# A change to a kernel

A Trainium2 kernel in raw Bass for eight cores. Each change is traced through the code before it is run; then its result is given, and at the end why.

## The inputs

From the reference program:

~~~python
kernel_name = 'mk_cond_resid_d2_seqx_r2_c8b920'
_drawn_inputs = setup_inputs
def setup_inputs(seed: int=0):
    np.random.seed(seed)
    _w = jnp.asarray
    def _rec_inputs():
        import jax
        import jax.numpy as jnp
        _rk = jax.random.key(seed)
        x = 7.22e-05 + 1 * jax.random.normal(jax.random.fold_in(_rk, 1), (8, 512, 1024), jnp.float32)
        _lenS = 512 - jax.random.randint(jax.random.fold_in(_rk, 7), (8,), 0, max(1, 512 // 4) + 1, jnp.int32)
        _lenS2 = 512 - jax.random.randint(jax.random.fold_in(_rk, 8), (8,), 0, max(1, 512 // 4) + 1, jnp.int32)
        cond_2048 = jax.random.bernoulli(jax.random.fold_in(_rk, 11), 0.5063, (8, 1024)).astype(jnp.float32)
        return (x, cond_2048)
    x, cond_2048 = _rec_inputs()
    def _L0_cond_setup():
        import jax, jax.numpy as jnp
        import numpy as np
        NH = 8
        NEG = -1e+30
        key = jax.random.key(seed)
        k1, k2, k3, k4 = jax.random.split(key, 4)
        B, D, T = (4, 512, 1024)
        x = jax.random.normal(k1, (B, D, T), dtype=jnp.float32)
        mask = jax.random.randint(k2, (B, T), 0, 2).astype(jnp.float32)
        lim = float(np.sqrt(6.0 / (D + D)))
        Wq = jax.random.uniform(k3, (D, D), dtype=jnp.float32, minval=-lim, maxval=lim)
        Wo = jax.random.uniform(k4, (D, D), dtype=jnp.float32, minval=-lim, maxval=lim)
        return {'x': x, 'mask': mask, 'Wq': Wq, 'Wo': Wo}
    _L0_cond_all = _L0_cond_setup()
    _L0_cond_in = {k: v for k, v in _L0_cond_all.items() if k in ('Wq', 'Wo')}
    del _L0_cond_all
    def _L1_cond_setup():
        import jax, jax.numpy as jnp
        import numpy as np
        key = jax.random.key(seed)
        k1, k2 = jax.random.split(key)
        B, T, C, K = (4, 2048, 1024, 4)
        x = jax.random.normal(k1, (B, T, C), dtype=jnp.float32)
        w = jax.random.normal(k2, (K, 1, C), dtype=jnp.float32) * 0.1
        return {'x': x, 'w': w}
    _L1_cond_all = _L1_cond_setup()
    _L1_cond_in = {k: v for k, v in _L1_cond_all.items() if k in ()}
    del _L1_cond_all
    return {'x': x, 'cond_2048': cond_2048, 'L0_cond_Wq': _L0_cond_in['Wq'], 'L0_cond_Wo': _L0_cond_in['Wo']}
def setup_inputs(seed=0):
    import zlib
    import numpy as np
    out = dict(_drawn_inputs(seed))
    spreads = {}
    factors = {}
    for name, (base, spread) in spreads.items():
        noise = np.random.default_rng([zlib.crc32(name.encode()), seed]).standard_normal(out[name].shape)
        drawn = base * np.exp(spread * noise) if base else spread * noise
        out[name] = jnp.asarray(drawn.astype(out[name].dtype))
    for name, factor in factors.items():
        out[name] = (out[name] * factor).astype(out[name].dtype)
    return out
~~~

## The kernel

This version passes the check below. Parts that the changes do not touch are left out, as marked.

~~~python
from contextlib import ExitStack
import concourse.bass as bass
from concourse import mybir
F32, F32R, F16, I32 = mybir.dt.float32, mybir.dt.float32r, mybir.dt.float16, mybir.dt.int32
ALU, ACT, AX = mybir.AluOpType, mybir.ActivationFunctionType, mybir.AxisListType
CORES, D, T, HEADS, TAPS = 8, 512, 1024, 8, 8
P = 128
DK = D // HEADS
DC = D // P
PAIRS = HEADS // 2
TT = T // P
SCALE = DK ** -0.5
NEG = -1e30
PAD = TAPS - 1
ROW = PAD + D + TAPS
BANK = 512
SHORT = 576
NT = 5
UNITS = NT * PAIRS
WIDE, HALF = NT * P, SHORT // 2
VALUE_TILES = (0, 1, 2), (3, 4)
X_PAIR, O_BANK, N_BANK, FIFTH = 4, 6, 7, BANK - P
KINDS = "T", "Q", "V", "S", "PA", "PV", "X", "R", "O", "W", "C", "F", "MEAN", "MB"
BIG = 3e38
# ... lines 25 to 38 stand in the diff
MADE_BY = 5 * (0,) + (2, 3, 4, 5, 6, 7, 8, 9, 10, 11, 12) + 4 * (12,)
STORES = 0, 7, 5, 6, 1, 2, 3, 4
GROUPS = (0, 1), (1, 3), (3, 5), (5, TT)
FOUND_BANKS = 3, 1, 3, 1
WARM = 2, 2, 3, 2
# ... lines 44 to 50 left out
S0, S1, X0, X1, O, N = SLOTS = range(6)
class Memory:
    pass
class Plan:
# ... lines 55 to 57 left out
        self.nq = max(b - a for a, b in blocks)
# ... lines 59 to 61 left out
        self.use, self.count, self.turn = {}, [0] * len(SLOTS), 0
        for i in range(nt):
            self._add(("T", i), (S0, S1, X0, X1)[i % 4])
        for key in self.opening():
# ... lines 66 to 69 left out
        self.beside = self._beside()
# ... lines 71 to 93 left out
    def _add(self, key, slot=None):
        if key[0] in ("DEN", "RB", "MB"):
# ... lines 96 to 106 left out
    def pieces(self, u):
        heads = [(0, 1)] if u < 2 else [(0,), (1,)]
# ... lines 109 to 113 left out
    def opening(self):
        maxima, following = ([("M", u, piece) for piece in self.pieces(u)] for u in range(2))
# ... lines 116 to 121 left out
    def _beside(self):
        nt, units = self.nt, range(len(self.units))
        beside = {(u, i, late): [] for u in units for i in range(nt) for late in range(2)}
# ... lines 125 to 142 left out
        before = [(at - 1, nt - 1, 1)] if at > 0 else []
# ... lines 144 to 174 left out
def wait(eng, sem, value):
    if value > 0:
        eng.wait_ge(sem, value)
# ... lines 178 to 210 left out
def setup_pool(nc, pool, m):
# ... lines 212 to 222 left out
    nc.gpsimd.memset(m.xg[:, :, 0:PAD], 0.0).then_inc(m.shapes_ready, 1)
# ... lines 224 to 226 left out
def setup_sync(nc, sp, m):
    sp.dma_start(m.mask[:], m.maskT).then_inc(m.mask_in, 16)
    sp.dma_start(m.wq_t[:], m.wqT.rearrange("(c p) n -> p c n", p=P)).then_inc(m.wq_in, 16)
    sp.wait_ge(m.rows_in[SHORT // P], 16)
# ... lines 231 to 240 left out
        last = nc.tensor.matmul(m.mean_sums[:, c:c + 1], m.mean_row[:, c * P:(c + 1) * P], m.ones[:, 0:1],
                                start=True, stop=True)
# ... lines 243 to 258 left out
        last = nc.tensor.matmul(pos[:, j + 1:TT + 1], m.ones_h[:], m.mask_wide[:, j:j + 1].to_broadcast([P, TT - j]),
                                start=False, stop=True, skip_group_check=True)
# ... lines 261 to 267 left out
def setup_scalar(nc, act, m):
    act.wait_ge(m.shapes_ready, 2)
    nc.scalar.activation(m.ident_r[:], m.ident[:], ACT.Copy).then_inc(m.ident_ready, 1)
    act.wait_ge(m.wq_in, 16)
    nc.scalar.activation(m.wq_hi[:], m.wq_t[:], ACT.Copy).then_inc(m.wq_high, 1)
def setup_vector(nc, dve, m, r):
    pos = m.banks[7]
    def ranges():
# ... lines 276 to 280 left out
        nc.vector.tensor_scalar(m.tail[:], m.token_f[:], m.at_least_one[:], NEG, ALU.is_ge,
                                ALU.mult).then_inc(m.ranges_ready, 1)
    nc.vector.memset(m.mask_wide[:, TT:TT + 1], 0.0)
    nc.vector.memset(f32(r.q_parts[:, :, :, SHORT:WIDE]), 0.0).then_inc(m.blanked, 1)
# ... lines 285 to 295 left out
    nc.vector.scalar_tensor_tensor(m.from_end[:], m.mask[:], -1.0, m.from_end[:], ALU.add,
                                   ALU.mult).then_inc(m.mirrored, 1)
# ... lines 298 to 306 left out
    take_indices(nc, dve, m, 0, m.banks[FOUND_BANKS[0]]).then_inc(m.indices, 1)
    for group in range(1, len(GROUPS) - 1):
        choose(nc, dve, m, group)
        take_indices(nc, dve, m, group, m.banks[FOUND_BANKS[group]]).then_inc(m.indices, 1)
def sum_rows(nc, pool, m, tiles):
    for j in tiles:
# ... lines 313 to 315 left out
        if j:
            total = m.xg[:, 0, PAD:PAD + D] if j == 1 else m.mean_row[:]
            nc.gpsimd.tensor_tensor(m.mean_row[:], total, m.xg[:, j, PAD:PAD + D], ALU.add).then_inc(m.rows_summed, 1)
# ... lines 319 to 321 left out
        last = nc.gpsimd.tensor_tensor(m.wo_lo[:, c, :], m.wo_t[:, c, :], f32(m.wo_hi[:, c, :]), ALU.subtract)
# ... lines 323 to 328 left out
def path_memory(nc, plan):
    r = Memory()
    nq = plan.nq
    with ExitStack() as ctx:
        def sb(name, shape, dt=F32):
            return ctx.enter_context(nc.sbuf_tensor(f"{name}_general", shape, dt))
# ... lines 335 to 338 left out
        r.prob = sb("prob", [P, plan.n_p, 2, nq])
# ... lines 340 to 345 left out
def tensor_program(nc, pe, m, r, plan):
    nt, half = plan.nt, plan.half
    last_unit = len(plan.units) - 1
    def claim(key):
        wait(pe, m.free[plan.slot(key)], plan.before(key))
        return m.psum[plan.slot(key)]
# ... lines 352 to 377 left out
    def projected(p):
        for a in range(2):
            pe.wait_ge(m.free[plan.slot(("Q", p, a))], plan.after(("Q", p, a)))
# ... lines 381 to 388 left out
    def maxima(u, piece):
        p, (i, a, heads) = plan.units[u][1], piece
        s = claim(("M", u, piece))
        pe.wait_ge(m.q_high, 2 * (p + 1))
        for hh in heads:
            rows = slice(hh * DK, (hh + 1) * DK)
            high = r.q_parts[rows, p, 1, :]
            last = nc.tensor.matmul(s[:, hh, 0:half] if len(heads) > 1 else first_bank(s)[:, 0:half],
                                    high[:, i * P:(i + 1) * P], high[:, a * half:(a + 1) * half], start=True, stop=True)
        filled(last, ("M", u, piece))
# ... lines 399 to 407 left out
    def scores(u, i):
# ... lines 409 to 416 left out
        for n in range(4):
            for hh in range(2):
                rows = slice(hh * DK, (hh + 1) * DK)
# ... lines 420 to 425 left out
    def context(u, i):
        qb, p = plan.units[u]
        nq = plan.blocks[qb][1] - plan.blocks[qb][0]
        if i == 0:
            claim(("O", u))
            pe.wait_ge(m.mean_taken, 1)
            if qb == 0:
                for a in range(2):
                    pe.wait_ge(m.free[plan.slot(("V", p, a))], plan.after(("V", p, a)))
        pe.wait_ge(m.free[plan.slot(("S", u, i))], plan.after(("S", u, i)))
        for hh in range(2):
# ... lines 437 to 449 left out
    def spread(u):
        nq = plan.width(u)
# ... lines 452 to 454 left out
        for i in range(n):
            cols = min(P, nq - i * P)
# ... lines 457 to 461 left out
    def output_rows(j, pairs):
        if pairs[0] == 0:
            claim(("W", j))
        w = bank(("W", j))
        for c in pairs:
            for n, (ct, wo) in enumerate(((r.xt_hi, m.wo_hi), (r.xt_lo, m.wo_hi), (r.xt_hi, m.wo_lo))):
                last = nc.tensor.matmul(w, ct[:, c, j * P:(j + 1) * P], wo[:, c, :],
                                        start=c == 0 and n == 0, stop=c == PAIRS - 1 and n == 2)
        if pairs[-1] == PAIRS - 1:
            filled(last, ("W", j))
# ... lines 472 to 481 left out
    def work(key):
# ... lines 483 to 498 left out
        elif key[0] == "W":
            if key[1] == 0:
                pe.wait_ge(m.ctx_low, PAIRS)
# ... lines 502 to 511 left out
    for key in plan.opening():
# ... lines 513 to 527 left out
    pe.wait_ge(m.ctx_low, last_unit)
# ... lines 529 to 534 left out
    pe.wait_ge(m.ctx_low, last_unit + 1)
    for n, j in enumerate(late):
        output_rows(j, range(PAIRS - 1 if n < 3 else 0, PAIRS))
def scalar_program(nc, act, m, r, plan):
# ... lines 539 to 544 left out
    def high_of_rows(i):
        s = first_bank(ready(("T", i)))
        nc.scalar.activation(r.xt_hi[:, :, i * P:(i + 1) * P], s.rearrange("p (c n) -> p c n", c=DC),
                             ACT.Copy).then_inc(m.t_high, 1)
    def high_of_projection(p, a):
        s = ready(("Q", p, a))
        nc.scalar.activation(r.q_parts[:, p, 1, a * half:(a + 1) * half], s[:, 0:half],
                             ACT.Copy).then_inc(m.q_high, 1)
    def copy_values(p, a):
        s = ready(("V", p, a))
        tiles = plan.value_tiles(a)
        drained(nc.scalar.activation(r.v[:, p, tiles[0] * P:(tiles[-1] + 1) * P], s[:, 0:len(tiles) * P], ACT.Copy),
                ("V", p, a))
    def shift(u, hh):
        s = ready(("SH", u, hh))
        row, n = hh * DK, len(plan.tiles(u)) * P
        if u > 1:
            act.wait_ge(m.full[plan.slot(("S", u - 2, nt - 1))], plan.after(("S", u - 2, nt - 1)))
        drained(nc.scalar.activation(r.shift[row:row + 1, u % 2, 0:n], s[row:row + 1, 0:n], ACT.Copy),
                ("SH", u, hh))
    def probabilities(u, i):
        qb = plan.units[u][0]
        nq = plan.blocks[qb][1] - plan.blocks[qb][0]
        s = ready(("S", u, i))
        step = u * nt + i
        if step >= plan.n_p:
            act.wait_ge(m.contexts, step - plan.n_p + 1)
            act.wait_ge(m.summed, plan.summed(*divmod(step - plan.n_p, nt)))
        drained(nc.scalar.activation(r.prob[:, step % plan.n_p, :, 0:nq], s[:, :, 0:nq], ACT.Exp,
                                     bias=m.tail[:, i:i + 1], scale=SCALE), ("S", u, i))
    def raw_context(u):
        qb = plan.units[u][0]
        nq = plan.blocks[qb][1] - plan.blocks[qb][0]
        act.wait_ge(m.contexts, plan.contexts(u, nt - 1))
        wait(act, m.ctx_low, u - 1)
        nc.scalar.activation(r.raw[:, u % 2, 0:nq], m.psum[O][:, 0:nq], ACT.Copy).then_inc(m.free[O], 1)
    def high_of_context(u):
        qb, p = plan.units[u]
        q0, q1 = plan.blocks[qb]
        act.wait_ge(m.free[N], plan.after(("RB", u)))
        nc.scalar.activation(r.xt_hi[:, p, q0:q1], r.raw[:, u % 2, 0:q1 - q0], ACT.Copy).then_inc(m.ctx_high, 1)
    def mean_values():
        act.wait_ge(m.mean_summed, 1)
        nc.scalar.activation(m.xbar[:], m.mean_sums, ACT.Copy, scale=1.0 / T).then_inc(m.channel_mean, 1)
        act.wait_ge(m.mean_projected, 1)
        nc.scalar.activation(m.mean_hi[:], m.mean_column, ACT.Copy).then_inc(m.mean_high, 1)
    def mean_row():
        s = ready(("MB",))
        drained(nc.scalar.activation(m.mean_row[:], s, ACT.Copy), ("MB",))
    def extra(i):
        if i == 0:
            act.wait_ge(m.wq_low, DC)
            act.wait_ge(m.wo_low, 1)
            act.wait_ge(m.full[N], plan.after(("MB",)))
            act.wait_ge(m.free[N], plan.after(("MB",)))
# ... lines 600 to 621 left out
    nc.scalar.activation(m.wo_hi[:], m.wo_t[:], ACT.Copy).then_inc(m.wo_high, 1)
    for key in plan.opening():
# ... lines 624 to 637 left out
def vector_program(nc, dve, m, r, plan):
# ... lines 639 to 645 left out
    def low_of_rows(i):
        s = first_bank(ready(("T", i)))
        dve.wait_ge(m.t_high, i + 1)
        cols = slice(i * P, (i + 1) * P)
        drained(nc.vector.tensor_tensor(r.xt_lo[:, :, cols], s.rearrange("p (c n) -> p c n", c=DC),
                                        f32(r.xt_hi[:, :, cols]), ALU.subtract), ("T", i))
    def low_of_projection(p, a):
# ... lines 653 to 655 left out
        drained(nc.vector.tensor_tensor(low, s[:, 0:half], f32(high), ALU.subtract), ("Q", p, a))
# ... lines 657 to 659 left out
    def maxima(u, piece):
        i, a, heads = piece
        first = plan.tiles(u)[0]
        s = ready(("M", u, piece))
        s = s[:, :, 0:half] if len(heads) > 1 else first_bank(s)[:, 0:half].rearrange("p (o n) -> p o n", o=1)
        drained(nc.vector.tensor_reduce(r.neg_max[:, u % 2, a, heads[0]:heads[-1] + 1, i - first], s, AX.X,
                                        ALU.max, negate=True), ("M", u, piece))
        if piece == plan.pieces(u)[-1]:
            n = len(plan.tiles(u))
            for done in plan.pieces(u)[-2:]:
                dve.wait_ge(m.free[plan.slot(("M", u, done))], plan.after(("M", u, done)))
            if u > 1:
                for hh in range(2):
                    last = ("SH", u - 2, hh)
                    dve.wait_ge(m.full[plan.slot(last)], plan.after(last))
            nc.vector.tensor_tensor(r.neg_row[:, u % 2, 0:2 * n].rearrange("p (h i) -> p h i", h=2),
                                    r.neg_max[:, u % 2, 0, :, 0:n], r.neg_max[:, u % 2, 1, :, 0:n],
                                    ALU.min).then_inc(m.maxima_taken, 1)
# ... lines 678 to 683 left out
    def normalise(u):
        nq = plan.width(u)
        s = ready(("RB", u))
        dve.wait_ge(m.free[O], plan.after(("O", u)))
        raw = r.raw[:, u % 2, 0:nq]
        drained(nc.vector.tensor_tensor(raw, raw, s[:, 0:nq], ALU.mult), ("RB", u))
    def low_of_context(u):
        qb, p = plan.units[u]
        q0, q1 = plan.blocks[qb]
        dve.wait_ge(m.ctx_high, u + 1)
        nc.vector.tensor_tensor(r.xt_lo[:, p, q0:q1], r.raw[:, u % 2, 0:q1 - q0], f32(r.xt_hi[:, p, q0:q1]),
                                ALU.subtract).then_inc(m.ctx_low, 1)
    def add_attended(j):
        x, w = m.xg[:, j, PAD:PAD + D], first_bank(ready(("W", j)))
        dve.wait_ge(m.extra_added, j + 1)
        drained(nc.vector.scalar_tensor_tensor(x, w, m.valid[:, j:j + 1], x, ALU.mult, ALU.add), ("W", j))
    def conv_step(j, what):
        n = plan.conv_index[j, what]
        x, y = m.xg[:, j, PAD:PAD + D], m.y[:, j, :]
        wait(dve, m.conv, n)
        if what == "add":
            add_attended(j)
        elif what == 0:
            dve.wait_ge(m.free[plan.slot(("W", j))], plan.after(("W", j)))
# ... lines 708 to 710 left out
        else:
            tap = what - 1
            ins = nc.vector.scalar_tensor_tensor(y, m.xg[:, j, tap:tap + D],
# ... lines 714 to 739 left out
    take_indices(nc, dve, m, len(GROUPS) - 1, m.banks[FOUND_BANKS[-1]]).then_inc(m.indices, 1)
# ... lines 741 to 746 left out
    nc.vector.tensor_scalar(m.last_tap[:], m.xg[:, :, ROW - 1], 1.0, None, ALU.add).then_inc(m.taps_ready, 1)
    dve.wait_ge(m.taps_ready, 1)
    for key in plan.opening():
# ... lines 750 to 761 left out
def gpsimd_program(nc, pool, m, r, plan):
# ... lines 763 to 770 left out
    def add_extra(i):
        pool.wait_ge(m.extra_made, i + 1)
        to = m.xg[:, i, PAD:PAD + D]
        nc.gpsimd.tensor_tensor(to, to, m.y[:, plan.buffer(i), :], ALU.add).then_inc(m.extra_added, 1)
# ... lines 775 to 778 left out
    pool.wait_ge(m.free[N], plan.after(("MB",)))
# ... lines 780 to 783 left out
    for u, (qb, _) in enumerate(plan.units):
        nq = plan.blocks[qb][1] - plan.blocks[qb][0]
        total = r.prob_sum[:, u % plan.n_s, :, 0:nq]
        for i in range(1, nt):
            step = u * nt + i
            if i == 1:
                pool.wait_ge(m.free[plan.slot(("S", u, 0))], plan.after(("S", u, 0)))
# ... lines 791 to 796 left out
            pool.wait_ge(m.free[plan.slot(("S", u, i))], plan.after(("S", u, i)))
            nc.gpsimd.tensor_tensor(total, first, r.prob[:, step % plan.n_p, :, 0:nq], ALU.add).then_inc(m.summed, 1)
# ... lines 799 to 803 left out
    pool.wait_ge(m.stored, 16 * TT)
def unit(n):
    return divmod(n, PAIRS)
def joint(n):
# ... lines 808 to 828 stand in the diff
            for p, n in enumerate(units):
                beside[n] = beside.get(n, []) + [(("W", t, p), (N_BANK,) if p == 0 else None)]
        self.units = []
# ... lines 832 to 841 stand in the diff
                row += [(("R", n - 1), (O_BANK,))]
            for key, regions in row:
# ... lines 844 to 856 stand in the diff
    def _add(self, key, regions):
        key = key[:2] if key[0] in ("W", "C") else key
        if regions is None:
            return
        self.index[key] = self.counts.get(key[0], 0)
        self.counts[key[0]] = self.index[key] + 1
        self.banks[key] = regions
# ... lines 864 to 870 stand in the diff
        def sb(name, shape, dt=F32):
            return ctx.enter_context(nc.sbuf_tensor(f"{name}_short", shape, dt))
        r.xt_hi, r.xt_lo = sb("xt_hi", [P, DC, WIDE], F32R), sb("xt_lo", [P, DC, WIDE], F32R)
        r.q_parts = sb("q_parts", [P, PAIRS, 2, WIDE], F32R)
        r.v = sb("v", [P, PAIRS, WIDE])
        r.prob = sb("prob", [P, 2, 2, SHORT])
        r.turned, r.fifth = sb("turned", [P, 2, (NT - 1) * P]), sb("fifth", [P, 2, 2, P])
        r.ctx_hi, r.ctx_lo = sb("ctx_hi", [P, 2, PAIRS, P], F32R), sb("ctx_lo", [P, 2, PAIRS, P], F32R)
# ... lines 879 to 885 stand in the diff
        r.attended_mean = sb("attended_mean", [P, DC])
        r.tap_diag = [sb("tap_diag", [P, TAPS, P], F32R)]
    return r
def late_memory(nc, m, r):
    with ExitStack() as ctx:
        def sb(name, shape, dt=F32):
            return ctx.enter_context(nc.sbuf_tensor(f"{name}_late", shape, dt))
        r.rows_hi = [sb(f"rows_hi{n}", [P, PAD + D], F32R) for n in range(len(TENSOR_TILES))]
        r.rows_lo = [sb(f"rows_lo{n}", [P, PAD + D], F32R) for n in range(len(TENSOR_TILES))]
        r.tap_diag += [sb(f"tap_diag{n}", [P, TAPS, P], F32R) for n in range(1, len(TENSOR_TILES))]
def short_tensor(nc, pe, m, r, order):
    def claim(key):
        for k in order.prior[key]:
            pe.wait_ge(m.taken[k[0]], order.done(k))
        return m.banks[order.banks[key][0]]
    def taken(key):
        pe.wait_ge(m.taken[key[0]], order.done(key))
    def made(ins, key):
        ins.then_inc(m.made[key[0]], 1)
    def turn(out, rows):
        return nc.tensor.matmul(out, rows, m.ident[:], start=True, stop=True, is_transpose=True)
# ... lines 907 to 913 left out
    def project(p, a):
        q = claim(("Q", p, a))
        cols = slice(a * HALF, (a + 1) * HALF)
        if p == 0:
            pe.wait_ge(m.t_high, 3 if a == 0 else NT)
# ... lines 919 to 929 left out
    def values(p, a):
        v = claim(("V", p, a))
        taken(("Q", p, 1))
        pe.wait_ge(m.ident_ready, 1)
        pe.wait_ge(m.blanked, 1)
        for n, i in enumerate(VALUE_TILES[a]):
            for part in (1, 0):
                last = nc.tensor.matmul(v[:, n * P:(n + 1) * P], r.q_parts[:, p, part, i * P:(i + 1) * P],
                                        m.ident_r[:], start=part == 1, stop=part == 0)
# ... lines 939 to 950 stand in the diff
                keys = slice(a * HALF, (a + 1) * HALF)
                flags = {"start": term == 0, "stop": term == 2}
                if joint(n):
                    last = nc.tensor.matmul(s[:, a, 0:HALF], r.last_queries[:, p, own, :],
                                            r.q_parts[:, p, other, keys], **flags)
                else:
                    for hh in range(2):
                        rows = slice(hh * DK, (hh + 1) * DK)
                        last = nc.tensor.matmul(m.pairs[hh][:, a, 0:HALF], r.q_parts[rows, p, own, t * P:(t + 1) * P],
                                                r.q_parts[rows, p, other, keys], **flags)
        made(last, ("S", n))
    def turn_probabilities(key):
        kind, n = key
        s = claim(key)
        hh = 1 if kind == "PV" else 0
        pe.wait_ge(m.exps, exps_to(n) if joint(n) or hh else exps_to(n) - 1)
        for i in range(NT - 1):
# ... lines 968 to 978 stand in the diff
        if joint(n):
            last = turn(s[:, P:2 * P], r.recip[:, n % 2, 0:1].to_broadcast([P, P]))
        else:
            for hh in range(2):
                last = nc.tensor.matmul(s[hh * DK:(hh + 1) * DK, P:2 * P],
                                        r.recip[:, n % 2, hh:hh + 1].to_broadcast([P, DK]), m.ident[:],
                                        start=True, stop=True)
        made(last, ("R", n))
    def context(n):
        t, p = unit(n)
        s = claim(("O", n))
        if t == 0:
            taken(("V", p, 1))
        taken(("PA", n))
        if not joint(n):
            taken(("PV", n))
        pe.wait_ge(m.fifth_taken, n + 1)
# ... lines 996 to 1001 stand in the diff
                    probs, out = turned[rows, 0, heads], s[heads, 0:DK]
                else:
                    probs, out = turned[rows, hh, :], s[heads, 0:P]
                last = nc.tensor.matmul(out, r.v[rows, p, i * P + hh * DK:i * P + (hh + 1) * DK], probs,
                                        start=i == 0, stop=i == NT - 1)
        made(last, ("O", n))
    def output_rows(j, pairs):
        if pairs[0] == 0:
            claim(("W", j))
        w = m.banks[order.banks["W", j][0]]
        for p in pairs:
            pe.wait_ge(m.ctx_low, j * PAIRS + p + 1)
            pe.wait_ge(m.wo_high, p + 1)
            pe.wait_ge(m.wo_low, p + 1)
            for n, (ct, wo) in enumerate(((r.ctx_hi, m.wo_hi), (r.ctx_lo, m.wo_hi), (r.ctx_hi, m.wo_lo))):
                last = nc.tensor.matmul(w, ct[:, j % 2, p, :], wo[:, p, :],
                                        start=p == 0 and n == 0, stop=p == PAIRS - 1 and n == 2)
        if pairs[-1] == PAIRS - 1:
            made(last, ("W", j))
    def convolve_part(j, part):
        turn = TENSOR_TILES.index(j)
        if part:
            pe.wait_ge(m.rows_low, turn + 1)
            rows = r.rows_lo[turn]
        else:
            claim(("C", j))
            pe.wait_ge(m.taps_spread, (turn + 1) * TAPS)
            pe.wait_ge(m.rows_high, turn + 1)
            rows = r.rows_hi[turn]
        first = from_column(j)
        y = m.banks[order.banks["C", j][0]][:, first:D]
        for tap in range(TAPS):
# ... lines 1034 to 1050 left out
    def work(key):
        if key[0] == "T":
            transpose_rows(key[1])
        elif key[0] == "Q":
            project(*key[1:])
        elif key[0] == "V":
            values(*key[1:])
        elif key[0] == "S":
# ... lines 1059 to 1064 stand in the diff
            context(key[1])
        elif key[0] == "MEAN":
            mean_values()
        elif key[0] == "MB":
            mean_row()
        elif key[0] == "W":
            output_rows(key[1], [key[2]])
        elif key[0] == "C":
            convolve_part(*key[1:])
        elif key[0] == "F":
            search(nc, pe, m, len(GROUPS) - 1, claim(key))
    idle_products(nc, m, WARM[-1])
    for key in order.opening:
        work(key)
    for n in range(UNITS):
# ... lines 1080 to 1092 stand in the diff
    next_product = [0]
    def made(key):
        act.wait_ge(m.made[key[0]], order.done(key))
        return m.banks[order.banks[key][0]]
    def taken(ins, key):
        ins.then_inc(m.taken[key[0]], 1)
    def high_of_rows(i):
        s = made(("T", i))
        nc.scalar.activation(r.xt_hi[:, :, i * P:(i + 1) * P], s.rearrange("p (c n) -> p c n", c=DC),
                             ACT.Copy).then_inc(m.t_high, 1)
    def high_of_projection(p, a):
        s = made(("Q", p, a))
        nc.scalar.activation(r.q_parts[:, p, 1, a * HALF:(a + 1) * HALF], s[:, 0:HALF],
                             ACT.Copy).then_inc(m.q_high, 1)
    def copy_values(p, a):
        s, tiles = made(("V", p, a)), VALUE_TILES[a]
        taken(nc.scalar.activation(r.v[:, p, tiles[0] * P:(tiles[-1] + 1) * P], s[:, 0:len(tiles) * P], ACT.Copy),
              ("V", p, a))
    def probabilities(n):
        for hh in range(1 if joint(n) else 2):
            act.wait_ge(m.maxima_taken, exps_to(n) if joint(n) else exps_to(n) - 1 + hh)
            s = m.pairs[order.pair(n) + hh]
# ... lines 1115 to 1136 stand in the diff
            nc.scalar.activation(m.x_by_channel[:, c, :], m.x_by_channel[:, c, :], ACT.Copy, scale=1.0 / T,
                                 accum_out=r.xbar[:, c:c + 1]).then_inc(m.channel_mean, 1)
    def high_of_wo(c):
        act.wait_ge(m.wo_in, 16)
        nc.scalar.activation(m.wo_hi[:, c, :], m.wo_t[:, c, :], ACT.Copy).then_inc(m.wo_high, 1)
    def mean_row():
        s = made(("MB",))
        taken(nc.scalar.activation(m.mean_row[:], s, ACT.Copy), ("MB",))
    def spread_tap(turn, tap):
        j = TENSOR_TILES[turn]
        act.wait_ge(m.taps_ready, 1)
# ... lines 1148 to 1150 left out
    def high_of_attended(j):
        act.wait_ge(m.taken["W"], order.done(("W", j)))
        cols = slice(from_column(j), PAD + D)
        nc.scalar.activation(r.rows_hi[TENSOR_TILES.index(j)][:, cols], m.xg[:, j, cols],
                             ACT.Copy).then_inc(m.rows_high, 1)
    def product(n):
        j, tap = MADE[n]
        if n == 0:
            act.wait_ge(m.taps_ready, 1)
            act.wait_ge(m.taken["MB"], 1)
        if n >= PRODUCTS:
            act.wait_ge(m.extra_added, EXTRAS.index(MADE[n - PRODUCTS]) + 1)
        rows, factor = ((m.mean_row[:], m.invalid[:, j:j + 1]) if tap is None else
                        (m.xg[:, j, tap:tap + D], m.xg[:, j, PAD + D + tap:PAD + D + tap + 1]))
        nc.scalar.activation(r.product[:, n % PRODUCTS, :], rows, ACT.Copy, scale=factor).then_inc(m.extra_made, 1)
    def last_product(j):
        act.wait_ge(m.extra_added, EXTRAS.index((j, None)) + 1)
# ... lines 1168 to 1175 left out
    def copy_convolved(j):
        s = made(("C", j))
        cols = slice(from_column(j), D)
        taken(nc.scalar.activation(m.y[:, j, cols], s[:, cols], ACT.Copy), ("C", j))
    def work(key):
        if key[0] == "Q":
            high_of_projection(*key[1:])
        elif key[0] == "V":
            copy_values(*key[1:])
        elif key[0] == "MB":
# ... lines 1186 to 1201 stand in the diff
            for c in range(2):
                high_of_wo(2 * WO_AT.index(n) + c)
        products_to(MADE_BY[n])
        for turn, at in enumerate(SPREAD_AT):
            if at <= n < at + 3:
                for tap in range(3 * (n - at), min(3 * (n - at) + 3, TAPS)):
                    spread_tap(turn, tap)
        for j, at in ATTENDED_AT.items():
            if n == at:
# ... lines 1211 to 1219 stand in the diff
    copy_convolved(NT - 1)
def short_vector(nc, dve, m, r, order):
    next_step = [0]
    def made(key):
        dve.wait_ge(m.made[key[0]], order.done(key))
        return m.banks[order.banks[key][0]]
    def taken(ins, key):
        ins.then_inc(m.taken[key[0]], 1)
    def low_of_rows(i):
        s = made(("T", i))
        dve.wait_ge(m.t_high, i + 1)
        cols = slice(i * P, (i + 1) * P)
        taken(nc.vector.tensor_tensor(r.xt_lo[:, :, cols], s.rearrange("p (c n) -> p c n", c=DC),
                                      f32(r.xt_hi[:, :, cols]), ALU.subtract), ("T", i))
    def low_of_projection(p, a):
        s = made(("Q", p, a))
        dve.wait_ge(m.q_high, order.done(("Q", p, a)))
        low, high = (r.q_parts[:, p, n, a * HALF:(a + 1) * HALF] for n in range(2))
        taken(nc.vector.tensor_tensor(low, s[:, 0:HALF], f32(high), ALU.subtract), ("Q", p, a))
    def last_queries(p):
        dve.wait_ge(m.taken["Q"], order.done(("Q", p, 1)))
        dve.wait_ge(m.blanked, 2)
        for hh in range(2):
            rows = slice(hh * DK, (hh + 1) * DK)
            nc.vector.tensor_copy(r.last_queries[rows, p, :, hh * DK:(hh + 1) * DK],
                                  f32(r.q_parts[rows, p, :, (NT - 1) * P:SHORT])).then_inc(m.last_ready, 1)
# ... lines 1246 to 1254 left out
    def maxima(n, hh):
        dve.wait_ge(m.made["S"], n + 1)
        s = m.pairs[order.pair(n) + hh][:, :, 0:HALF]
        nc.vector.tensor_tensor_reduce(s, s, r.mask_row[:].rearrange("p (a k) -> p a k", a=2), -SCALE, BIG, ALU.add,
                                       ALU.min, r.neg_max[:, n % 2, hh:hh + 1]).then_inc(m.maxima_taken, 1)
    def invert(n):
        heads = slice(0, 1 if joint(n) else 2)
        dve.wait_ge(m.exps, exps_to(n))
        nc.vector.reciprocal(r.recip[:, n % 2, heads], r.sums[:, n % 2, heads]).then_inc(m.inverted, 1)
    def copy_spread(n):
# ... lines 1265 to 1283 stand in the diff
        dve.wait_ge(m.extra_added, EXTRAS.index((j, None)) + 1)
        taken(nc.vector.scalar_tensor_tensor(x, w, m.valid[:, j:j + 1], x, ALU.mult, ALU.add), ("W", j))
    def low_of_attended(j):
        turn = TENSOR_TILES.index(j)
        dve.wait_ge(m.taken["W"], order.done(("W", j)))
        dve.wait_ge(m.rows_high, turn + 1)
        cols = slice(from_column(j), PAD + D)
        nc.vector.tensor_tensor(r.rows_lo[turn][:, cols], m.xg[:, j, cols], f32(r.rows_hi[turn][:, cols]),
                                ALU.subtract).then_inc(m.rows_low, 1)
    def conv_step(j, tap):
        cols = from_column(j) or D
        x, y = m.xg[:, j, PAD:PAD + cols], m.y[:, j, 0:cols]
        if tap == PAD:
            if j < NT:
                dve.wait_ge(m.taken["W"], order.done(("W", j)))
            else:
                dve.wait_ge(m.extra_added, EXTRAS.index((j, None)) + 1)
            dve.wait_ge(m.taken["MB"], 1)
            dve.wait_ge(m.wo_low, DC)
            ins = nc.vector.tensor_scalar(y, x, m.last_tap[:, j:j + 1], None, ALU.mult)
        else:
            dve.wait_ge(m.conv, CONV_STEPS.index((j, tap - 1 if tap else PAD)) + 1)
            ins = nc.vector.scalar_tensor_tensor(y, m.xg[:, j, tap:tap + cols],
# ... lines 1307 to 1313 left out
    def work(key):
        if key[0] == "Q":
            low_of_projection(*key[1:])
        elif key[0] == "F":
            taken(take_indices(nc, dve, m, len(GROUPS) - 1, m.banks[order.banks[key][0]]), key)
    low_of_wq(nc, dve, m)
    nc.vector.tensor_scalar(r.mask_row[:], m.order_h[:, 0:SHORT], m.rank[:, TT:TT + 1], NEG, ALU.is_ge,
                            ALU.mult).then_inc(m.chain, 1)
    for i in range(NT):
        low_of_rows(i)
    for key in order.opening:
# ... lines 1325 to 1333 stand in the diff
            add_attended(ADD_AT.index(n))
        for j, at in ATTENDED_AT.items():
            if n == at + 1:
                low_of_attended(j)
        conv_to(CONV_BY[n][0])
        for key in order.units[n]:
# ... lines 1340 to 1346 left out
        if PAIRS <= n < 2 * PAIRS:
            last_queries(n - PAIRS)
        if n == TAPS_AT:
            for j in range(TT):
                dve.wait_ge(m.rows_in[j], 16)
            dve.wait_ge(m.shapes_ready, 3)
            nc.vector.tensor_scalar(m.last_tap[:], m.xg[:, :, ROW - 1], 1.0, None,
# ... lines 1354 to 1365 stand in the diff
    conv_to(CONV_TAIL[1])
    normalise(UNITS - 1)
    low_of_context(UNITS - 1)
    add_attended(NT - 1)
    low_of_attended(NT - 1)
    conv_to(len(CONV_STEPS))
def short_gpsimd(nc, pool, m, r, order):
# ... lines 1373 to 1375 left out
    def store(j):
        if j in TENSOR_TILES:
            pool.wait_ge(m.taken["C"], order.done(("C", j)))
            if from_column(j):
                pool.wait_ge(m.conv, CONV_STEPS.index((j, PAD - 1)) + 1)
        elif j in POOL_TILES:
            pool.wait_ge(m.extra_added, EXTRAS.index((j, PAD - 1)) + 1)
        else:
            pool.wait_ge(m.conv, CONV_STEPS.index((j, PAD - 1)) + 1)
        scatter(j)
    def low_of_wo_chunk(c):
        pool.wait_ge(m.wo_high, c + 1)
        nc.gpsimd.tensor_tensor(m.wo_lo[:, c, :], m.wo_t[:, c, :], f32(m.wo_hi[:, c, :]),
                                ALU.subtract).then_inc(m.wo_low, 1)
    def extra(n):
        j, tap = EXTRAS[n]
        x, y = m.xg[:, j, PAD:PAD + D], m.y[:, j, :]
        if n == 0:
            pool.wait_ge(m.taken["MB"], 1)
        if tap == 0:
            pool.wait_ge(m.last_products, POOL_TILES.index(j) + 1)
        if tap:
            pool.wait_ge(m.extra_added, n)
        if (j, tap) in MADE:
            made = MADE.index((j, tap))
            pool.wait_ge(m.extra_made, made + 1)
            more = r.product[:, made % PRODUCTS, :]
        else:
            more = m.mean_row[:]
        to = x if tap is None else y
        ins = nc.gpsimd.tensor_tensor(to, to, more, ALU.add)
        ins.then_inc(m.extra_added, 1)
    pool.wait_ge(m.taken["F"], 1)
# ... lines 1409 to 1416 left out
def cond_attn_conv(nc, x_rows, x, maskT, wqT, woT, wo, out):
    with ExitStack() as ctx:
        def sb(name, shape, dt=F32):
            return ctx.enter_context(nc.sbuf_tensor(name, shape, dt))
# ... lines 1421 to 1431 left out
        m.xg = sb("xg", [P, TT, ROW])
# ... lines 1433 to 1442 left out
        m.x_by_channel, m.wo_by_row = sb("x_by_channel", [P, DC, T]), sb("wo_by_row", [P, DC, D])
# ... lines 1444 to 1447 left out
        m.pairs = [s[:] for s in two]
        m.banks = [s[:, a, :] for s in two for a in range(2)] + [s[:, :] for s in one]
# ... lines 1450 to 1461 left out
        m.ctx_high, m.ctx_low, m.maxima_taken = sem("ctx_high"), sem("ctx_low"), sem("maxima_taken")
        m.contexts, m.summed, m.conv = sem("contexts"), sem("summed"), sem("conv")
        m.stored, m.zeroed, m.taps_ready = sem("stored"), sem("zeroed"), sem("taps_ready")
        m.mean_projected, m.mean_taken = sem("mean_projected"), sem("mean_taken")
        m.mean_high = sem("mean_high")
        m.extra_made, m.extra_added, m.last_products = sem("extra_made"), sem("extra_added"), sem("last_products")
        m.normalised = sem("normalised")
        m.taps_spread, m.rows_high, m.blanked = sem("taps_spread"), sem("rows_high"), sem("blanked")
        m.made = {kind: sem(f"made_{kind}") for kind in KINDS}
# ... lines 1471 to 1477 stand in the diff
        m.full, m.free = sems("full", len(SLOTS)), sems("free", len(SLOTS))
        with ExitStack() as early:
            def early_sb(name, shape, dt=F32):
                return early.enter_context(nc.sbuf_tensor(name, shape, dt))
            m.choice = early_sb("choice", [P, TT, T], F16)
            m.order_i, m.order_h = early_sb("order_i", [P, T], I32), early_sb("order_h", [P, T], F16)
            m.before = early_sb("before", [P, P], F16)
# ... lines 1485 to 1530 left out
~~~

## The check

Each version is built for the chip and then run in the instruction-level simulator with its race detector on. The run must end, and the outputs must be finite and agree with the reference within bounds. A version can fail by a data race, a semaphore race, a deadlock, NaN or inf, wrong values, a read of memory that it has not written, or a refusal by the build. The simulator fills memory that was never written with NaN and refuses most reads of bytes that still belong to an earlier tile.

## Change 1, to the kernel above

~~~diff
--- before.py
+++ after.py
@@ -25,14 +25,15 @@
 CHAIN = 3
 TENSOR_TILES, POOL_TILES = (0, 2, 4), (7,)
 MEANS_AT, WO_AT, TAPS_AT, ATTENDED_AT = (0, 1), (3, 4), 5, {0: 7, 2: 15}
-OUTPUT_AT = (5, 5, 6, 6), (10, 10, 11, 11), (13, 13, 14, 14), (17, 17, 17, 17)
+OUTPUT_AT = (5, 5, 6, 6), (10, 10, 11, 11), (13, 13, 14, 14), (17, 17, 17, 17), (19,)
 ADD_AT = 7, 12, 15, 18
 TAP_ORDER = (PAD,) + tuple(range(PAD))
 CONV_STEPS = [(j, tap) for tap in TAP_ORDER for j in (5, 6)] + [(j, tap) for j in (1, 3, 4) for tap in TAP_ORDER]
-CONV_BY = 6 * ((0, 0),) + ((1, 2), (2, 4), (5, 6), (7, 9), (11, 12), (14, 16), (16, 17), (18, 19), (20, 21), (21, 22),
-                           (22, 23), (24, 24), (26, 27), (28, 30))
-CONV_TAIL = 31, 32
-EXTRAS = [(j, None) for j in (0, 5, 6, 1, 7, 2)] + [(7, tap) for tap in range(PAD)] + [(3, None), (4, None)]
+CONV_BY = 6 * ((0, 0),) + ((0, 2), (2, 4), (5, 6), (7, 9), (11, 12), (14, 16), (16, 17), (18, 19), (20, 21), (21, 22),
+                           (22, 23), (24, 24), (24, 26), (26, 29))
+CONV_TAIL = 30, 32
+FIRST_COLUMN = 160
+EXTRAS = [(j, None) for j in (5, 0, 6, 1, 7, 2)] + [(7, tap) for tap in range(PAD)] + [(3, None), (4, None)]
 SPREAD_AT = 5, 10, 14
 MADE = [(j, tap) for j, tap in EXTRAS if j < NT or tap is not None]
 PRODUCTS = 3
@@ -808,21 +809,23 @@
     return n >= (NT - 1) * PAIRS
 def exps_to(n):
     return 2 * (n + 1) if not joint(n) else 2 * (NT - 1) * PAIRS + n + 1 - (NT - 1) * PAIRS
+def joint_scores(n):
+    return [k for k in ((n, n + 1) if n == (NT - 1) * PAIRS else (n + 1,)) if k < UNITS]
 def from_column(j):
-    return D // 2 if j == NT - 1 else 0
+    return FIRST_COLUMN if j == NT - 1 else 0
 class Order:
     def __init__(self):
         self.index, self.banks, self.prior = {}, {}, {}
         self.counts, self.holder = {}, {}
         self.opening = [(("T", 0), (0,)), (("T", 1), (2,)), (("T", 2), (4,)), (("T", 3), (5,)), (("T", 4), (O_BANK,)),
-                        (("Q", 0, 0), (N_BANK,)), (("Q", 0, 1), (4,)), (("Q", 1, 0), (5,))]
-        beside = {0: [(("Q", 1, 1), (O_BANK,)), (("V", 0, 0), (N_BANK,)), (("V", 0, 1), (4,))],
+                        (("Q", 0, 0), (N_BANK,)), (("Q", 0, 1), (4,))]
+        beside = {0: [(("Q", 1, 0), (5,)), (("Q", 1, 1), (O_BANK,)), (("V", 0, 0), (N_BANK,)), (("V", 0, 1), (4,))],
                   1: [(("Q", 2, 0), (N_BANK,)), (("Q", 2, 1), (O_BANK,)), (("V", 1, 0), (N_BANK,)),
                       (("V", 1, 1), (4,))],
                   2: [(("Q", 3, 0), (N_BANK,)), (("Q", 3, 1), (4,)), (("V", 2, 0), (N_BANK,)), (("V", 2, 1), (5,)),
                       (("MEAN",), (N_BANK,))],
                   3: [(("V", 3, 0), (4,)), (("V", 3, 1), (5,)), (("F",), (4,))],
-                  4: [(("MB",), (N_BANK,))],
+                  5: [(("MB",), (X_PAIR + 1,))],
                   8: [(("C", 0, 0), (N_BANK,))], 9: [(("C", 0, 1), None)],
                   16: [(("C", 2, 0), (N_BANK,)), (("C", 2, 1), None)]}
         for t, units in enumerate(OUTPUT_AT):
@@ -832,10 +835,15 @@
         for key, regions in self.opening:
             self._add(key, regions)
         for n in range(UNITS):
-            row = [(("S", n), (0, 1, 2, 3) if not joint(n) else (2 * (n % 2), 2 * (n % 2) + 1))]
+            row = []
+            if joint(n):
+                row += self._probabilities(n - 1) if joint(n - 1) else []
+                row += [(("S", k), (2 * (k % 2), 2 * (k % 2) + 1)) for k in joint_scores(n)]
+            else:
+                row += [(("S", n), (0, 1, 2, 3))]
             if n > 1:
                 row += [(("O", n - 2), (O_BANK,))]
-            if n:
+            if n and not joint(n - 1):
                 row += self._probabilities(n - 1)
             row += beside.get(n, [])
             if n:
@@ -844,13 +852,13 @@
                 self._add(key, regions)
             self.units.append([key for key, _ in row])
         n = UNITS - 1
-        for key, regions in [(("O", n - 1), (O_BANK,)), (("PA", n), (X_PAIR,)), (("R", n), (1,)),
-                             (("W", NT - 1), (N_BANK,)), (("O", n), (3,)), (("C", NT - 1), (0,))]:
+        for key, regions in self._probabilities(n) + [
+                (("O", n - 1), (O_BANK,)), (("R", n), (1,)), (("O", n), (3,)), (("C", NT - 1), (0,))]:
             self._add(key, regions)
         self.opening = [key for key, _ in self.opening]
     def _probabilities(self, n):
         if joint(n):
-            return [(("PA", n), (X_PAIR,))]
+            return [(("PA", n), (X_PAIR,)), (("X", n), (X_PAIR + 1,))]
         return [(("PA", n), (X_PAIR,)), (("PV", n), (X_PAIR + 1,))]
     def pair(self, n):
         return n % 2 if joint(n) else 0
@@ -864,7 +872,9 @@
         self.prior[key] = sorted({self.holder[n] for n in regions if n in self.holder})
         self.holder.update({n: key for n in regions})
     def done(self, key):
-        return exps_to(key[1]) if key[0] == "S" else self.index[key] + 1
+        if key[0] in ("S", "X"):
+            return exps_to(key[1]) if key[0] == "S" else key[1] + 1
+        return self.index[key] + 1
 def short_memory(nc, m):
     r = Memory()
     with ExitStack() as ctx:
@@ -879,7 +889,8 @@
         r.last_queries = sb("last_queries", [P, PAIRS, 2, P], F32R)
         r.mask_row = sb("mask_row", [P, SHORT])
         r.neg_max, r.sums, r.recip = sb("neg_max", [P, 2, 2]), sb("sums", [P, 2, 2]), sb("recip", [P, 2, 2])
-        r.spread = sb("spread", [P, P])
+        r.turned_last = m.x_by_channel[:, 2:4, 0:(NT - 1) * P]
+        r.spread, r.context = sb("spread", [P, P]), sb("context", [P, 2, P])
         r.product = m.x_by_channel[:, 0:2, :].rearrange("p c t -> p (c t)")[:, 0:PRODUCTS * D].rearrange(
             "p (n d) -> p n d", d=D)
         r.xbar = sb("xbar", [P, DC])
@@ -939,12 +950,14 @@
         made(last, ("V", p, a))
     def scores(n):
         t, p = unit(n)
-        if n:
+        if n and not joint(n - 1):
             turn_fifth(n - 1)
         taken(("Q", p, 1))
         claim(("S", n))
         if joint(n):
             pe.wait_ge(m.last_ready, 2 * (p + 1))
+            if joint(n - 2):
+                pe.wait_ge(m.fifth_taken, (NT - 1) * PAIRS)
         s = m.pairs[order.pair(n)]
         for term, (own, other) in enumerate(((1, 1), (1, 0), (0, 1))):
             for a in range(2):
@@ -968,11 +981,14 @@
             last = turn(s[:, i * P:(i + 1) * P], r.prob[:, n % 2, hh, i * P:(i + 1) * P])
         made(last, key)
     def turn_fifth(n):
-        wait(pe, m.fifth_taken, n if not joint(n + 1) else n - 1)
-        for hh in range(1 if joint(n) else 2):
-            pe.wait_ge(m.exps, exps_to(n) if joint(n) else exps_to(n) - 1 + hh)
-            last = turn(m.pairs[order.pair(n + 1)][0:DK, hh, FIFTH:BANK], r.prob[:, n % 2, hh, (NT - 1) * P:SHORT])
-        return last
+        if joint(n):
+            s = claim(("X", n))[0:DK, 0:P]
+            turn(s, r.prob[:, n % 2, 0, (NT - 1) * P:SHORT]).then_inc(m.made["X"], 1)
+            return
+        wait(pe, m.fifth_taken, n)
+        for hh in range(2):
+            pe.wait_ge(m.exps, exps_to(n) - 1 + hh)
+            turn(m.pairs[0][0:DK, hh, FIFTH:BANK], r.prob[:, n % 2, hh, (NT - 1) * P:SHORT])
     def spread(n):
         s = claim(("R", n))
         pe.wait_ge(m.inverted, n + 1)
@@ -996,6 +1012,8 @@
         for i in range(NT):
             rows = slice(0, P if i < NT - 1 else DK)
             turned = r.turned[:, :, i * P:(i + 1) * P] if i < NT - 1 else r.fifth[:, n % 2, :, :]
+            if joint(n) and i < NT - 1:
+                turned = r.turned_last[:, n % 2:, i * P:(i + 1) * P]
             for hh in range(2):
                 heads = slice(hh * DK, (hh + 1) * DK)
                 if joint(n):
@@ -1059,6 +1077,8 @@
             scores(key[1])
         elif key[0] in ("PA", "PV"):
             turn_probabilities(key)
+        elif key[0] == "X":
+            turn_fifth(key[1])
         elif key[0] == "R":
             spread(key[1])
         elif key[0] == "O":
@@ -1080,13 +1100,13 @@
         for key in order.units[n]:
             work(key)
     last = UNITS - 1
+    turn_probabilities(("PA", last))
+    turn_fifth(last)
     context(last - 1)
-    turn_fifth(last).then_inc(m.made["X"], 1)
-    turn_probabilities(("PA", last))
     spread(last)
-    output_rows(NT - 1, [0, 1, 2])
+    output_rows(NT - 1, [1])
     context(last)
-    output_rows(NT - 1, [3])
+    output_rows(NT - 1, [2, 3])
     convolve_part(NT - 1, 0)
     convolve_part(NT - 1, 1)
 def short_scalar(nc, act, m, r, order):
@@ -1115,22 +1135,27 @@
             nc.scalar.activation(r.prob[:, n % 2, hh, :].rearrange("p (a k) -> p a k", a=2), s[:, :, 0:HALF], ACT.Exp,
                                  bias=r.neg_max[:, n % 2, hh:hh + 1], scale=-1.0,
                                  accum_out=r.sums[:, n % 2, hh:hh + 1]).then_inc(m.exps, 1)
-            if n and hh == 0:
+            if n and hh == 0 and not joint(n - 1):
                 copy_fifth(n - 1)
     def copy_turned(key):
-        taken(nc.scalar.activation(r.turned[:, 1 if key[0] == "PV" else 0, :], made(key), ACT.Copy), key)
+        kind, n = key
+        to = r.turned_last[:, n % 2, :] if joint(n) else r.turned[:, 1 if kind == "PV" else 0, :]
+        taken(nc.scalar.activation(to, made(key), ACT.Copy), key)
     def copy_fifth(n):
-        heads = slice(0, 1 if joint(n) else 2)
-        nc.scalar.activation(r.fifth[0:DK, n % 2, heads, :], m.pairs[order.pair(n + 1)][0:DK, heads, FIFTH:BANK],
-                             ACT.Copy).then_inc(m.fifth_taken, 1)
+        if joint(n):
+            act.wait_ge(m.made["X"], n + 1 - (NT - 1) * PAIRS)
+            turned, to = m.banks[X_PAIR + 1][0:DK, 0:P], r.fifth[0:DK, n % 2, 0, :]
+        else:
+            turned, to = m.pairs[0][0:DK, :, FIFTH:BANK], r.fifth[0:DK, n % 2, :, :]
+        nc.scalar.activation(to, turned, ACT.Copy).then_inc(m.fifth_taken, 1)
     def high_of_context(n):
         t, p = unit(n)
         nq = DK if joint(n) else P
         if t > 1 and p == 0:
             act.wait_ge(m.made["W"], order.done(("W", t - 2)))
         act.wait_ge(m.normalised, n + 1)
-        o = m.banks[order.banks["O", n][0]]
-        nc.scalar.activation(r.ctx_hi[:, t % 2, p, 0:nq], o[:, 0:nq], ACT.Copy).then_inc(m.ctx_high, 1)
+        nc.scalar.activation(r.ctx_hi[:, t % 2, p, 0:nq], r.context[:, n % 2, 0:nq],
+                             ACT.Copy).then_inc(m.ctx_high, 1)
     def channel_means(half):
         act.wait_ge(m.x_in[half], 16)
         for c in (2 * half, 2 * half + 1):
@@ -1186,16 +1211,23 @@
             mean_row()
         elif key[0] in ("PA", "PV"):
             copy_turned(key)
+        elif key[0] == "X":
+            copy_fifth(key[1])
+        elif key[0] == "S" and joint(key[1]):
+            probabilities(key[1])
     for i in range(NT):
         high_of_rows(i)
     for key in order.opening:
         work(key)
     for n in range(UNITS):
-        probabilities(n)
-        if n > 1:
-            high_of_context(n - 2)
+        if not joint(n):
+            probabilities(n)
+            if n > 1:
+                high_of_context(n - 2)
         for key in order.units[n]:
             work(key)
+            if joint(n) and key == ("O", n - 2):
+                high_of_context(n - 2)
         if n in MEANS_AT:
             channel_means(MEANS_AT.index(n))
         if n in WO_AT:
@@ -1211,9 +1243,8 @@
                 high_of_attended(j)
             if n == at + (2 if j == 0 else 1):
                 copy_convolved(j)
-    act.wait_ge(m.made["X"], 1)
+    copy_turned(("PA", UNITS - 1))
     copy_fifth(UNITS - 1)
-    copy_turned(("PA", UNITS - 1))
     high_of_context(UNITS - 2)
     high_of_context(UNITS - 1)
     high_of_attended(NT - 1)
@@ -1265,19 +1296,19 @@
         taken(nc.vector.tensor_copy(r.spread[:], made(("R", n))[:, P:2 * P]), ("R", n))
     def normalise(n):
         dve.wait_ge(m.taken["R"], order.done(("R", n)))
-        o = made(("O", n))
+        o, to = made(("O", n)), r.context[:, n % 2, :]
         if joint(n):
             for hh in range(2):
                 rows, cols = (slice(hh * DK, (hh + 1) * DK),) * 2
-                last = nc.vector.tensor_tensor(o[rows, 0:DK], o[rows, 0:DK], r.spread[rows, cols], ALU.mult)
+                last = nc.vector.tensor_tensor(to[rows, 0:DK], o[rows, 0:DK], r.spread[rows, cols], ALU.mult)
         else:
-            last = nc.vector.tensor_tensor(o[:, 0:P], o[:, 0:P], r.spread[:], ALU.mult)
+            last = nc.vector.tensor_tensor(to, o[:, 0:P], r.spread[:], ALU.mult)
         last.then_inc(m.normalised, 1)
     def low_of_context(n):
         t, p = unit(n)
         nq = DK if joint(n) else P
         dve.wait_ge(m.ctx_high, n + 1)
-        nc.vector.tensor_tensor(r.ctx_lo[:, t % 2, p, 0:nq], m.banks[order.banks["O", n][0]][:, 0:nq],
+        nc.vector.tensor_tensor(r.ctx_lo[:, t % 2, p, 0:nq], r.context[:, n % 2, 0:nq],
                                 f32(r.ctx_hi[:, t % 2, p, 0:nq]), ALU.subtract).then_inc(m.ctx_low, 1)
     def add_attended(j):
         x, w = m.xg[:, j, PAD:PAD + D], made(("W", j))
@@ -1325,9 +1356,9 @@
         work(key)
     dve.wait_ge(m.chain, CHAIN + 1)
     for n in range(UNITS):
-        maxima(n, 0)
-        if not joint(n):
-            maxima(n, 1)
+        for k in joint_scores(n) if joint(n) else [n]:
+            for hh in range(1 if joint(k) else 2):
+                maxima(k, hh)
         if n > 1:
             normalise(n - 2)
         if n in ADD_AT:
@@ -1354,12 +1385,10 @@
                                     ALU.add).then_inc(m.taps_ready, 1)
             dve.wait_ge(m.taps_ready, 1)
         conv_to(CONV_BY[n][1])
-        if n < UNITS - 1:
-            invert(n)
+        invert(n)
         if n:
             copy_spread(n - 1)
     normalise(UNITS - 2)
-    invert(UNITS - 1)
     conv_to(CONV_TAIL[0])
     low_of_context(UNITS - 2)
     copy_spread(UNITS - 1)
@@ -1471,7 +1500,7 @@
         m.taken = {kind: sem(f"taken_{kind}") for kind in KINDS if kind not in ("S", "O")}
         m.exps, m.inverted, m.last_ready = sem("exps"), sem("inverted"), sem("last_ready")
         m.fifth_taken = sem("fifth_taken")
-        m.taken["S"], m.taken["O"] = m.exps, m.ctx_low
+        m.taken["S"], m.taken["O"], m.taken["X"] = m.exps, m.normalised, m.fifth_taken
         m.rows_low, m.wo_rows_in = sem("rows_low"), sem("wo_rows_in")
         m.x_in = sems("x_in", 2)
         m.rows_in = sems("rows_in", TT)
~~~

### Trace

1. The diff, hunk by hunk.
 - Constants: OUTPUT_AT gains `(19,)`, so W(4,0) moves into unit 19. CONV_BY and CONV_TAIL change, the head of EXTRAS is reordered, and FIRST_COLUMN = 160 is new.
 - Order: `joint_scores` is added, Q(1,0) leaves the opening, and MB moves to unit 5, bank 5. Joint rows put probabilities and S(k) in a new order, and the tail list changes.
 - `_probabilities` and `done`: kind X for joint units, bank 5, counted as key[1] + 1.
 - Memory: `turned_last` is a view of x_by_channel[:, 2:4, 0:512]; `context` is a new SBUF tile [P, 2, P].
 - Tensor: `scores`, `turn_fifth`, `context`, `work` and the tail.
 - Scalar: `copy_turned`, `copy_fifth`, `high_of_context`, and joint `probabilities` called from `work`.
 - Vector: `normalise` writes r.context, maxima run ahead, and invert(19) enters the loop.
 - Semaphores: taken["O"] is normalised and taken["X"] is fifth_taken.

2. Constants. CONV_BY has 6 + 14 = 20 entries, one per unit. CONV_STEPS has 16 + 24 = 40. Step 24 is (3, PAD) and needs taken W of 4, given by add_attended(3) at unit 18. Unit 17 ends at 24 (steps 0 to 23), and unit 18 runs `conv_to(24)` after the add and then `conv_to(26)`. Step 32, (4, PAD), comes after add_attended(4), because CONV_TAIL stops at 32.
 EXTRAS now starts (5, 0, 6). MADE filters out 5, 6 and (7, None), so it still reads 0, 1, 2 and so on. Step 0 waits for extra_added of 1 and tile 0's add for 2. The counts hold.

3. FIRST_COLUMN. The vector part takes columns 0:160. `copy_convolved` takes 160:512, and rows_hi and rows_lo take 160:519, which covers 352 + 7 entries. The moving slice of the convolution is left out, but `first` feeds the printed output slice. The printed parts agree.

4. Opening and MB. Q keeps its order 00, 01, 10, 11, so its counts are unchanged. Row 5 is S5, O3, PA4, PV4, MB, W(0,0), W(0,1), R4. MB claims bank 5 behind PV4, and PV5 in row 6 claims it behind MB. Could product 0 wait on MB before ACT copies it? ACT runs the keys of unit 5 before `products_to(MADE_BY[5])`, so no. PE's `mean_row` body is left out.

5. r.context. normalise(n) writes slot n % 2, ACT reads it after normalised n + 1, and the vector engine reads it after ctx_high n + 1. normalise(n + 2) waits for taken R from copy_spread(n + 2), which follows low_of_context(n) on the vector engine, and low_of_context(n) waited for ACT's read. The o bank is free once normalised counts n + 1, since o is read only there. This closes.

6. turned_last and X. Products use 1536 of the 2048 elements in channels 0:2, so channels 2:4 do not overlap them. ACT's own channel_means at unit 1 last wrote channels 2:4 in the printed lines, long before unit 17. For n = 17, `turned_last[:, 1:, ...]` indexed by 0 is slot 1, matching `copy_turned`. X(n) follows PA(n) on PE, so the exps wait has passed; its output is [64, 128] in bank 5. made["X"] counts n + 1 - 16, and fifth_taken counts n + 1 across both kinds. These agree.

7. Rows of the joint units, from the loop:
 - n = 16: S16 (banks 0, 1), S17 (banks 2, 3), O14, PA15, PV15, C(2,0), R15.
 - n = 17: PA16, X16, S18, O15, then R16 at the end.
 - n = 18: PA17, X17, S19, O16, R17.
 - n = 19: PA18, X18, O17, W(4,0), R18.
 PSUM first: S17 claims banks 2 and 3 behind S15, exps of 32. S18 claims banks 0 and 1 behind S16, and also waits `m.fifth_taken, (NT - 1) * PAIRS` = 16, so copy_fifth(15) has left those banks. Closed for PSUM.

8. The SBUF side of running a unit ahead: which slot of r.prob does each exp write? r.prob is [P, 2, 2, SHORT], and the exp writes `r.prob[:, n % 2, hh, :]`.
 - exp(16) writes slot 0, head 0. Slot 0 held unit 14, whose PA14 and PV14 copies ACT awaited in row 15, and whose fifth ACT copied in probabilities(15). Ordered.
 - exp(18), in row 17, writes slot 0 after ACT has awaited made PA16 and made X16. Ordered.
 - exp(19), in row 18, writes slot 1 after PA17 and X17. Ordered.
 - exp(17) writes slot 1, head 0. Slot 1, head 0 holds unit 15's probabilities. Who has read them by then?

9. Readers of unit 15's slot 1, head 0. turn_fifth(15) runs inside scores(16), ahead of S16, so it is done. PA15 reads `r.prob[:, n % 2, hh, i * P:(i + 1) * P]` with n = 15, hh = 0, i = 0..3: columns 0 to 511 of exactly that slot and head. On PE, PA15 is issued after S16, S17 and O14.
 ACT walks the same row: `elif key[0] == "S" and joint(key[1]): probabilities(key[1])` runs exp(16), then exp(17); at O14 it runs high_of_context(14); only then does `copy_turned(("PA", 15))` wait for made PA15. So ACT's wait for PA15 comes after the write it would need to precede.

10. Is there another path from PA15 to exp(17)? exp(17) waits only `m.maxima_taken, exps_to(n)` = 32 + 2 = 34; no line is left out between that wait and the activation. The 34th increment is maxima(17) on the vector engine, which waits `m.made["S"], n + 1` = 18, raised by S17. S17 precedes PA15 on PE, so its completion says nothing of PA15. Earlier vector work belongs to unit 15 and earlier, and maxima(16) waits for made S of 17; neither needs PA15. copy_fifth(15) in probabilities(16) depends on turn_fifth(15), also ahead of PA15. Any signal from PA15 comes from its own completion or from later PE work, and none reaches ACT before exp(17).
 In the reverse direction, PA15 waits exps of exps_to(15) = 32 and the claim on PA14; exp(17) raises exps to 34, so PA15 does not wait for it either. The two accesses are unordered.

11. The old rows avoided this: S17 was in row 17 and exp(17) ran in unit 17, after ACT had awaited made PA15 and PV15 in unit 16. That order went away when `joint_scores(16)` became [16, 17]. PV15 reads head 1, which a joint exp does not write, so only PA15 is exposed. r.sums and r.neg_max slot 1 are safe: invert(15) waited for exps 32 before maxima(17) on the vector queue.

12. Could a deadlock come sooner? In row 16, O14 claims bank 6 behind R14, whose copy_spread(14) ends vector unit 15. R15 claims behind O14, released by normalise(14) in vector unit 16. In unit 19, invert(19) needs exp(19), which ACT ran in row 18. The tail PA19, X19, O18, R19, O19, C4 matches the list's banks. No cycle appears in the printed lines.

13. Weighing. Banks, counts and slots check out, except that exp(17) rewrites r.prob slot 1, head 0 with nothing ordering it after PA15's transposes. In time PA15 may often finish first, since two maxima and exp(16) lie in between, so values may even be right; but the engines are independent (the Trainium skill, the architecture overview, says they synchronise only through semaphores), and a race detector reports the missing order. The expected first failure is a data race on r.prob.

Verdict before the run: it fails with a data race (chance of passing: 6 in 100).

### Result

The version failed with a data race.

~~~text
RaceCondition: Single-core race (core 0)
READ(xg) without proper synchronization with prior op WRITE(xg) that updates rows_in5 to 16, but this READ only waited on rows_in5 >= 0. The prior op is SDMA packets on SWDGE queue 0 (qPoolDynamic) engines 0,1,2,3,4,5,6,7,8,9,10,11,12,13,14,15 (#5 on engine 0).
Prior Instruction I-5278 :  PL DMACopy out=[dt.float32@xg_set+2642:[[4216, 128], [1, 520]]] in=[dt.float32@x_rows_set:[[520, 1024], [1, 520]], dt.int32@token_at_set+5:[[8, 128], [1, 1]], R[Pool_last_index_5276]] queue=qPoolDynamic mode=Copy oob_is_err=True cce_op=AluOpType.bypass single_packet=False ant_dge_precooked=False  update:S[rows_in5]+=16
Current Instruction I-5294 :  PL TensorTensor wait:S[taken_MB]>=1 out=[dt.float32@xg_set+2642:[[4216, 128], [1, 512]]] in=[dt.float32@xg_set+2642:[[4216, 128], [1, 512]], dt.float32@mean_row_set:[[512, 128], [1, 512]]] op=AluOpType.add  update:S[extra_added]++1
~~~

## Trying a fix

The message says that Pool's add on tile 5 (I-5294) reads `xg` after waiting only for `taken_MB`, while the gather I-5278 signals `rows_in5`. Issuing both from Pool does not order them. The old first entry, `(0, None)`, is in `MADE`; its `extra_made` wait reached `taps_ready`, and so every `rows_in`. The new `EXTRAS` begins with `(5, None)`, whose `more` is `mean_row`, so that wait is skipped. A repair must put all gathers before the first extra: waiting for `taps_ready` at `n == 0` also covers tiles 6 and 7 and keeps the new order. The other unordered access found is in steps 8 to 10: `joint_scores(16)` lets exp(17) overwrite `r.prob` slot 1, head 0, while PA15 reads it. ACT must wait for `made["PA"]` of 16 there; `n - 2` gives that count and leaves the S17 row early.

~~~diff
--- before.py
+++ after.py
@@ -1132,4 +1132,6 @@
         for hh in range(1 if joint(n) else 2):
             act.wait_ge(m.maxima_taken, exps_to(n) if joint(n) else exps_to(n) - 1 + hh)
+            if joint(n):
+                act.wait_ge(m.made["PA"], order.done(("PA", n - 2)))
             s = m.pairs[order.pair(n) + hh]
             nc.scalar.activation(r.prob[:, n % 2, hh, :].rearrange("p (a k) -> p a k", a=2), s[:, :, 0:HALF], ACT.Exp,
@@ -1422,4 +1424,5 @@
         if n == 0:
             pool.wait_ge(m.taken["MB"], 1)
+            pool.wait_ge(m.taps_ready, 1)
         if tap == 0:
             pool.wait_ge(m.last_products, POOL_TILES.index(j) + 1)
~~~

`taps_ready` follows the vector engine's waits for all `rows_in`, so the tile 5 add is ordered after its gather. PA15 needs exps of 32, not exp(17), and O14 before it needs only results of earlier units, so the new ACT wait should close no cycle. No memory is added. The main risk is another fault of this large change, hidden by the early stop or resting on left-out lines. Chance of passing: 77 in 100.

The patched version passed the check.

The run confirms that the two waits together pass; neither hunk was run alone, so the `r.prob` race stays unproven, and the patched version was not run on a chip. The patch cures the fault and keeps the new `EXTRAS` order. It gives up exp(17) starting before PA15 ends, and tile 5's add starting before all gathers; by the printed lines `rows_in[5]` alone would do for the reported add, since the second extra, `(0, None)`, still reaches `taps_ready` through `extra_made`; that was not run. So "A repair must put all gathers before the first extra" is too strong. The 32 in "PA15 needs exps of 32" is not PA15's own wait, which is 31: PE waits for 32 before it, in `turn_fifth(15)`.

## Why change 1 failed

The DMA rule decides, and it is on the Trainium skill's DMA page: data has landed only at the full completion count, and being issued from the same engine does not replace the wait. Before the change, the tile 5 add came later on Pool's queue and inherited the order that the first extra had taken through `extra_made`.

A chip could be harmed too: the add may read stale rows, or the late gather may overwrite the sum. How often is not run.

The trace in hindsight. The class was reached by a wrong cause: the trace blamed r.prob, the message names xg.

Step 2 was the deciding place. It counted the `EXTRAS` reorder but never asked which wait covered tile 5's rows.

False: step 10, "PA15 waits exps of exps_to(15) = 32": PA has hh = 0, so its own wait is 31. Step 7's row 16 omits C(2,1), and its row 17 omits W(3,0) to W(3,3). Step 13's "expected first failure" on r.prob: the run stopped at `xg`.

The r.prob race still follows from the printed lines, but no run reported it: the first run stopped at xg, and the patched version orders both places. Step 5's order of low_of_context rested on left-out lines.

To carry over. When a list that sets the order of an engine's work is rearranged, recheck which waits the new first entry still performs. An order that an earlier entry supplied through a chain of semaphores, such as a gather's completion, is lost if the new first entry skips that wait and nothing else supplies the order.
